# A change to a kernel

A Trainium2 kernel in Tile. Each change is traced through the code before it is run; then its result is given, and at the end why.

## The inputs

From the reference program:

~~~python
kernel_name = 'mk_gnn_resnorm_d2_gnn_r32_086d25'
~~~

The reference program's inputs, by name, type and shape:

~~~text
x: float32 [3125, 256]
src: int32 [53125]
dst: int32 [53125]
edge_attr_32: float32 [53125, 32]
edge_type_3: int32 [53125]
L0_gnn_w1q: float32 [256, 256]
L0_gnn_b1q: float32 [256]
L0_gnn_w1k: float32 [256, 256]
L0_gnn_b1k: float32 [256]
L0_gnn_w1v: float32 [256, 256]
L0_gnn_b1v: float32 [256]
L0_gnn_w1s: float32 [256, 256]
L0_gnn_b1s: float32 [256]
L0_gnn_g1: float32 [256]
L0_gnn_be1: float32 [256]
L0_gnn_w2q: float32 [256, 256]
L0_gnn_b2q: float32 [256]
L0_gnn_w2k: float32 [256, 256]
L0_gnn_b2k: float32 [256]
L0_gnn_w2v: float32 [256, 256]
L0_gnn_b2v: float32 [256]
L0_gnn_w2s: float32 [256, 256]
L0_gnn_b2s: float32 [256]
L0_gnn_g2: float32 [256]
L0_gnn_be2: float32 [256]
L1_gnn_W: float32 [3, 3, 256, 256]
L1_gnn_root: float32 [3, 256, 256]
L1_gnn_bias: float32 [3, 256]
L1_gnn_nn_w: float32 [256, 32]
L1_gnn_nn_b: float32 [256]
~~~

## The kernel

This version passes the check below. Parts that the changes do not touch are left out, as marked.

~~~python
from contextlib import ExitStack
import concourse.bass as bass
import concourse.tile as tile
from concourse import mybir
from concourse.masks import make_identity
from concourse._compat import with_exitstack
F32 = mybir.dt.float32
BF16 = mybir.dt.bfloat16
F8 = mybir.dt.float8e4
I32 = mybir.dt.int32
AF = mybir.ActivationFunctionType
OP = mybir.AluOpType
AX = mybir.AxisListType
PSUM = bass.MemoryType.PSUM
DRAM = bass.MemoryType.DRAM
P = 128
N = 3125
NT = 25
NP = NT * P
NL = N - (NT - 1) * P
D = 256
H = 4
HD = D // H
HC = HD + 1
AC = H * HC
R = 3
E = 53125
T = 416
EP = T * P
TF = E // P
TR = E - TF * P
# ... lines 32 to 34 left out
KA = 98
KB = ND * R
PADDST = KA * ND - 1
DD = 32
PW = 36
G = 8
NG = T // G
CH = 8
NCH = T // CH
ZROW = EP
BIG = 1e30
EPS = 1e-5
FP = 64
PR = T // 2
Q4 = T // 4
# ... lines 50 to 56 stand in the diff
KW = D + 1
SLACK = 2
def last_group(i, rows):
# ... lines 60 to 65 stand in the diff
        if i == len(values) or values[i] != values[first]:
            yield first, i, values[first]
            first = i
def bc(ap, axis, n):
    a = ap.unsqueeze(axis)
    shape = list(a.shape)
    shape[axis] = n
    return a.to_broadcast(shape)
def rows_of(idx):
    return bass.IndirectOffsetOnAxis(ap=idx, axis=0)
def view(t, offset, ap):
    a = t[:] if not isinstance(t, bass.AP) else t
    return bass.AP(tensor=a.tensor, offset=a.offset + offset, ap=ap)
def floor42(V, sp, v, shape, name):
    qi = sp.tile(shape, I32, name=name + "_i")
# ... lines 81 to 84 left out
    V.scalar_tensor_tensor(m, q, -float(KN), v, op0=OP.mult, op1=OP.add)
    t = sp.tile(shape, F32, name=name + "_t")
    for op, d in ((OP.is_lt, 1.0), (OP.is_ge, -1.0)):
        edge = 0.0 if op == OP.is_lt else float(KN)
        V.tensor_single_scalar(t, m, edge, op=op)
# ... lines 90 to 93 left out
def gnn_kernel(ctx: ExitStack, tc: tile.TileContext, A, out):
    nc = tc.nc
    V, S, TE, GP, SY = nc.vector, nc.scalar, nc.tensor, nc.gpsimd, nc.sync
    const = ctx.enter_context(tc.tile_pool(name="look", bufs=1))
    dram = ctx.enter_context(tc.tile_pool(name="lookd", bufs=1, space=DRAM))
    pen_d = dram.tile([FP + EP + 2 * P], F32, name="pen_rows")
    ld_d = dram.tile([EP], F32, name="ld_rows")
    kv_1 = dram.tile([NP, KV], F32, name="kv_tab1")
    ident = const.tile([P, P], F32, name="identf")
    make_identity(nc, ident)
    ones = const.tile([P, P], F32, name="oness")
    V.memset(ones, 1.0)
    src_c = const.tile([P, T], I32, name="src_c")
    nr_c = const.tile([P, T], F32, name="nr_c")
# ... lines 108 to 114 stand in the diff
    k_high = const.tile([P, Q4], F32, name="k_high")
    flag = const.tile([1, 1], I32, name="flag")
    xT = const.tile([P, 2, NP], F32, name="xT")
    nnw = const.tile([P, D], F32, name="nnwf")
    L = dict(ident=ident, nnw=nnw, ones=ones, src_c=src_c, nr_c=nr_c, kr_c=kr_c, g_off=g_off, q_row=q_row, k_off=k_off,
             g_low=g_low, g_high=g_high, k_low=k_low, k_high=k_high, pen_d=pen_d, ld_d=ld_d, kv_1=kv_1, xT=xT)
    with tc.tile_pool(name="lk", bufs=1) as sp, tc.tile_pool(name="lkw", bufs=2) as wp, \
            tc.tile_pool(name="lkps", bufs=1, space=PSUM) as ps, \
            tc.tile_pool(name="lkps2", bufs=2, space=PSUM) as ps2:
        x = sp.tile([P, NT, D], F32, name="xf")
# ... lines 125 to 128 left out
        rows = {}
        for name in ("dst", "src", "edge_type_3"):
            t = sp.tile([RB, B, P], I32, name=name + "_r")
            if name == "dst":
                GP.iota(t[:, B - 1, :].rearrange("r (a c) -> r a c", c=32), pattern=[[1, 4], [0, 32]], base=N,
# ... lines 134 to 142 left out
        w, bias = kv_weights(tc, A, 1, sp)
# ... lines 144 to 148 left out
        V.tensor_copy(d, rows["dst"])
# ... lines 150 to 155 left out
        first, last = ends[:, 0, :], ends[:, 1, :]
# ... lines 157 to 165 left out
        V.tensor_tensor(v[:, :, :P - 1], d[:, :, :P - 1], d[:, :, 1:], op=OP.subtract)
        V.tensor_reduce(worst[:RB, 0:1], v[:, :, :P - 1], AX.XY, OP.max)
        c = sp.tile([64, T], F32, name="c64")
        V.tensor_tensor(c, halves[:, 0, :], halves[:, 1, :], op=OP.subtract)
        V.tensor_reduce(worst[:64, 1:2], c, AX.X, OP.max)
        V.tensor_tensor(c[:, :T - 1], halves[:, 1, :T - 1], halves[:, 0, 1:], op=OP.subtract)
# ... lines 172 to 174 left out
        TE.transpose(wt, worst, ident)
        w1 = sp.tile([3, 1], F32, name="w1")
        V.tensor_reduce(w1, wt, AX.X, OP.max)
        wu = ps.tile([P, T], F32, name="smallps")[:1, :3]
        TE.transpose(wu, w1, ident[:3, :3])
        bad = sp.tile([1, 6], F32, name="bad")
        V.tensor_reduce(bad[:, 0:1], wu, AX.X, OP.max)
        r1 = sp.tile([1, T], F32, name="r1")
        for i, (tiles, width) in enumerate(((2, W2), (4, KN), (G, P))):
            n = T // tiles
# ... lines 185 to 191 stand in the diff
        V.tensor_tensor(ahead, first[:, G::G], ahead, op=OP.subtract)
        V.tensor_reduce(bad[:, 5:6], ahead, AX.X, OP.max)
        need = sp.tile([1, NG - 1], F32, name="need")
        least = [max([0] + [(i + 1) * m for m in (KM, P) for i in range(NT) if last_group(i, m) <= g])
                 for g in range(NG - 1)]
        for a, b, m in runs(least):
            V.memset(need[:, a:b], float(m))
        V.tensor_tensor(need, need, first[:, G::G], op=OP.subtract)
        V.tensor_reduce(bad[:, 4:5], need, AX.X, OP.max)
        lim = sp.tile([1, PR], F32, name="lim")
        for a, b, m in runs([query_blocks(g) for g in range(NG)]):
            V.memset(lim[:, 4 * a:4 * b], float(m * P - W2 if m < NT else BIG))
        V.tensor_tensor(lim, first[:, ::2], lim, op=OP.subtract)
# ... lines 205 to 227 left out
        _, dm = floor42(V, sp, d.rearrange("r b c -> r (b c)"), [RB, B * P], "d42")
# ... lines 229 to 232 left out
        V.tensor_copy(s_f, rows["src"])
        nr = sp.tile([RB, B, P], F32, name="nr")
        V.tensor_single_scalar(rows["dst"], rows["dst"], P - 1, op=OP.bitwise_and)
        V.tensor_copy(nr, rows["dst"])
        for col, u in ((src_c, s_f), (nr_c, nr), (kr_c, kr)):
# ... lines 238 to 240 left out
            V.tensor_copy(col, t)
        pid = sp.tile([P, 1], F32, name="pid")
        GP.iota(pid, pattern=[[0, 1]], base=0, channel_multiplier=1, allow_small_or_imprecise_dtypes=True)
        V.tensor_copy(q_row, first[:, ::2])
        ni = sp.tile([1, NG], I32, name="ni")
        V.tensor_single_scalar(ni, q_row[:, ::4], 7, op=OP.logical_shift_right)
        nf = sp.tile([1, NG], F32, name="nf")
        V.tensor_copy(nf, ni)
        V.tensor_scalar(g_off, nf, float(AC), None, op0=OP.mult)
# ... lines 250 to 256 stand in the diff
            t = sp.tile([P, 1], F32, name=f"pt{m}")
            for e in range(m, P, m):
                V.tensor_single_scalar(t, pid, float(e), op=OP.is_ge)
                V.scalar_tensor_tensor(pm, t, -float(m), pm, op0=OP.mult, op1=OP.add)
            b = ps.tile([P, T], F32, name="smallps")
            TE.matmul(b[:, :n], ones[:1, :], u, start=True, stop=True)
            V.tensor_scalar(low, b[:, :n], pm, None, op0=OP.is_le)
            V.tensor_scalar(high, low, -1.0, 1.0, op0=OP.mult, op1=OP.add)
        raw = sp.tile([P, 2, DD], F32, name="nnw_raw")
        SY.dma_start(raw, A["L1_gnn_nn_w"].rearrange("(k p) d -> p k d", p=P))
        t = ps2.tile([P, T], F32, name="colf")[:DD, :D]
        for k in range(2):
            TE.transpose(t[:, k * P:(k + 1) * P], raw[:, k, :], ident)
        for k in (0, 64):
            S.copy(nnw[k:k + DD, :], t)
            SY.dma_start(nnw[k + DD:k + DD + 1, :], A["L1_gnn_nn_b"].unsqueeze(0))
        for i in range(0, NT, 2):
# ... lines 274 to 281 left out
            st = wp.tile([P, 2, KV], F32, name="kvs")
            store_keys_values(tc, i, n, bias, pj, st, kv_1)
    go = nc.values_load(flag, min_val=0, max_val=1,
                        skip_runtime_bounds_check_because="the result of a comparison")
# ... lines 286 to 289 left out
def kv_weights(tc, A, n, sp):
    SY = tc.nc.sync
    w = sp.tile([P, 2, 2 * D], F32, name="wkv")
    bias = sp.tile([P, 2 * D], F32, name="bkv")
# ... lines 294 to 302 left out
def store_keys_values(tc, i, n, bias, pj, st, table):
    V, SY = tc.nc.vector, tc.nc.sync
    V.tensor_tensor(st[:, :n, :D], pj[:, :n, :D], bc(bias[:, :D], 1, n), op=OP.add)
    for u in range(n):
        v4 = st[:, u, D:].rearrange("p (h c) -> p h c", h=H)
        V.tensor_tensor(v4[:, :, :HD], pj[:, u, D:].rearrange("p (h c) -> p h c", h=H),
                        bias[:, D:].rearrange("p (h c) -> p h c", h=H), op=OP.add)
    V.memset(st[:, :n, D:].rearrange("p t (h c) -> p t h c", h=H)[:, :, :, HD:], 1.0)
    SY.dma_start(table[i * P:(i + n) * P, :].rearrange("(i p) c -> p i c", p=P), st[:, :n, :])
@with_exitstack
def sorted_edges(ctx: ExitStack, tc: tile.TileContext, A, out, L):
    nc = tc.nc
    V, S, TE, GP, SY = nc.vector, nc.scalar, nc.tensor, nc.gpsimd, nc.sync
    ident = L["ident"]
    def gather(dst, table, idx):
        return GP.indirect_dma_start(out=dst, out_offset=None, in_=table, in_offset=rows_of(idx))
    const = ctx.enter_context(tc.tile_pool(name="sc", bufs=1))
    dram = ctx.enter_context(tc.tile_pool(name="sd", bufs=1, space=DRAM))
    iota = const.tile([P, P], F32, name="iotas")
# ... lines 322 to 336 stand in the diff
    ident, iota, dram, gather, xT = L["ident"], L["iota"], L["dram"], L["gather"], L["xT"]
    scale = HD ** -0.5
    with tc.tile_pool(name="a1", bufs=1) as one, tc.tile_pool(name="kvf", bufs=6) as kp, \
            tc.tile_pool(name="a3", bufs=3) as sp, tc.tile_pool(name="a2", bufs=2) as sp2, \
            tc.tile_pool(name="qdp", bufs=2, space=PSUM) as qps, \
            tc.tile_pool(name="a1p", bufs=1, space=PSUM) as ps1, tc.manual_schedule():
        acc = one.tile([P, (NT + 1) * AC], F32, name="accf")
        al = one.tile([P, T + 2, H], F32, name="alf")
        stats = one.tile([P, 2, NT, 6], F32, name="bnst")
        neg = one.tile([G * H, G * H], F32, name="negi")
        soft = ps1.tile([P, 512], F32, name="soft")
        node = ps1.tile([P, 2, P], F32, name="nodeps")
        part = ps1.tile([P, 2, P], F32, name="partps")
        alt_p = soft[:G * H, :3 * P].rearrange("r (s e) -> r s e", s=3)
        less_p = soft[:, 3 * P:3 * P + G * H]
# ... lines 352 to 358 stand in the diff
            qw = sp.tile([P, D], F32, name="qw")
            _, at = nc.values_load_multi_w_load_instructions(
                L["q_row"][:, g * 4:g * 4 + 4], engines=[SY.engine], min_val=0, max_val=N + 3,
                skip_runtime_bounds_check_because="a pair's first dst: a node, or one of the padding's")
            for a in range(4):
                SY.dma_start(qw[a * W2:(a + 1) * W2, :], q_tab[bass.ds(at[a], W2), :])
            lds[g], qws[g] = ldb, qw
        def penalties(g):
            pn = sp.tile([G * H, 2 * P + 1], F32, name="pn")
            SY.dma_start(pn, view(L["pen_d"], g * G * P, [[P, G], [0, H], [1, 2 * P + 1]]))
            pns[g] = pn
        def rows(g, table):
            kv = kp.tile([P, G, KV], F32, name="kvg")
            for j in range(G):
                gather(kv[:, j, :], table[:, :], L["src_c"][:, g * G + j:g * G + j + 1])
            kvs[g] = kv
        def windows(g):
            oht = sp2.tile([P, 2, P], F32, name="oht")
            V.tensor_scalar(oht.rearrange("p k e -> p (k e)"), lds.pop(g), L["wid"], None, op0=OP.is_equal)
# ... lines 378 to 390 left out
        def turn(g):
            for s in range(3):
                TE.transpose(alt_p[:, s, :], al[:, g * G + s:g * G + s + G, :].rearrange("p t h -> p (t h)"), ident)
# ... lines 394 to 423 left out
        def add(g):
            if g % 4 == 0:
                tos[g // 4] = nc.values_load_multi_w_load_instructions(
                    L["g_off"][:, g:g + 4], engines=[V.engine], min_val=0, max_val=(NT - 1) * AC,
                    skip_runtime_bounds_check_because="the block of a group's first dst, at most that of the padding's")[1]
            po = pos.pop(g)
            for m, e in ((L["g_low"], 0), (L["g_high"], AC)):
                c = acc[:, bass.ds(tos[g // 4][g % 4] + e, AC)]
                V.scalar_tensor_tensor(c, po, m[:, g:g + 1], c, op0=OP.mult, op1=OP.add)
# ... lines 433 to 439 left out
        def finish(i):
            blk = slice(i * P, (i + 1) * P)
            q = {}
            def divide():
                a = acc[:, i * AC:(i + 1) * AC].rearrange("p (h c) -> p h c", h=H)
                rd = sp2.tile([P, H], F32, name="rdf")
                V.tensor_single_scalar(rd, a[:, :, HD], 1e-30, op=OP.max)
                V.reciprocal(rd, rd)
                q["a"] = sp2.tile([P, D], F32, name="naf")
                V.tensor_tensor(q["a"].rearrange("p (h c) -> p h c", h=H), a[:, :, :HD], bc(rd, 2, HD), op=OP.mult)
            def skip(p):
                for c in range(2):
                    for k in range(2):
                        TE.matmul(p[:, c, :], wqs[:, k, D + c * P:D + (c + 1) * P], xT[:, k, blk],
                                  start=(k == 0), stop=False)
                    TE.matmul(p[:, c, :], q["a"][:, c * P:(c + 1) * P], ident, start=False, stop=True)
            def keep(p):
                for c in range(2):
                    S.activation(xT[:, c, blk], p[:, c, :], AF.Identity, bias=cols[:, 0, c:c + 1])
            def stat():
                e = P if i < NT - 1 else NL
# ... lines 461 to 484 stand in the diff
                V.bn_aggr(mv[:, c, :], stats[:, c].rearrange("p i s -> p (i s)"))
            sc = one.tile([P, 2, 2], F32, name=f"sc{n}")
            S.activation(sc[:, 0, :], mv[:, :, 1], AF.Sqrt, bias=L["eps"])
            V.reciprocal(sc[:, 0, :], sc[:, 0, :])
            V.tensor_mul(sc[:, 0, :], sc[:, 0, :], cols[:, 1, :])
            V.tensor_mul(sc[:, 1, :], mv[:, :, 0], sc[:, 0, :])
            V.tensor_sub(sc[:, 1, :], cols[:, 2, :], sc[:, 1, :])
            return sc
        def normalise(sc, a, b):
            for c in range(2):
                y = xT[:, c, a:b]
                S.activation(y, y, AF.Identity, scale=sc[:, 0, c:c + 1], bias=sc[:, 1, c:c + 1])
                V.scalar_tensor_tensor(y, y, 0.1, y, op0=OP.mult, op1=OP.max)
        GP.iota(iota, pattern=[[1, P]], base=0, channel_multiplier=0, allow_small_or_imprecise_dtypes=True)
        for k in range(P // W2):
            GP.iota(L["wid"][k * W2:(k + 1) * W2, :], pattern=[[0, 1]], base=0, channel_multiplier=1,
# ... lines 501 to 503 left out
        for n in (1, 2):
# ... lines 505 to 515 left out
            else:
                w2, bias2 = kv_next
                kv_tab = dram.tile([NP, KV], F32, name="kv_tab2")
                normalise(sc, 0, 2 * P)
                for i in range(0, NT, 2):
                    m = min(2, NT - i)
                    pj = qps.tile([P, 2, 2, D], F32, name="qdf").rearrange("p a k c -> p a (k c)")
                    keys_values(tc, xT, i, m, w2, pj)
                    if i + 2 < NT:
                        normalise(sc, (i + 2) * P, min(i + 4, NT) * P)
                    if i % 8 == 0:
                        st = kp.tile([P, G, KV], F32, name="kvg")
                    store_keys_values(tc, i, m, bias2, pj, st[:, i % 8:i % 8 + m], kv_tab)
                    V.memset(acc[:, i * AC:(i + 2) * AC], 0.0)
            for g in range(2):
                rows(g, kv_tab)
            for i in range(QB):
                project_queries(i)
            for g in range(3):
                loads(n, g)
# ... lines 536 to 544 stand in the diff
                    loads(n, it + 3)
# ... lines 546 to 553 stand in the diff
                if it < NG:
                    queries(it, 1)
                    logits(it, 0)
                if 0 <= it - 4 < NG:
                    sums(it - 4)
                if 0 <= it - 2 < NG:
                    maxima(it - 2)
                if 0 <= it - 1 < NG:
                    turn(it - 1)
                if it < NG:
                    logits(it, 1)
                if 0 <= it - 2 < NG:
                    weigh(it - 2, G if it < NG else 4)
                if 0 <= it - 3 < NG:
                    nodes_of(it - 3)
                if 0 <= it - 4 < NG:
                    add(it - 4)
# ... lines 571 to 579 stand in the diff
                    keeps.append(lambda keep=keep: keep(part))
                    stat.append(f)
                elif i < NT:
                    project_queries(i)
                    i += 1
                while done < NT and it - 4 == last_group(done, P):
                    ready.append(finish(done))
                    ready[-1][0]()
                    done += 1
                if it + 1 < NG:
                    queries(it + 1, 0)
                if it + 2 < NG:
                    rows(it + 2, kv_tab)
                elif n == 2 and len(xrs) < 2:
# ... lines 594 to 614 left out
        mv = one.tile([KM, NT, 2], F32, name="mvl")
        rs = one.tile([KM, 2, NT], F32, name="rsl")
# ... lines 617 to 625 left out
        steps = [(i, min(4, NT - i)) for i in range(0, NT, 4)]
        normalise(sc, 0, 4 * KM)
        t = back(*steps[0])
        for s, (i, m) in enumerate(steps):
            if s + 1 < len(steps):
                j, k = steps[s + 1]
                normalise(sc, j * KM, (j + k) * KM)
                after = back(j, k)
            for u in range(m):
                st = sp.tile([KM, 6], F32, name="lnst")
                V.bn_stats(st, t[:KM, u, :])
                V.bn_aggr(mv[:, i + u, :], st)
            e = slice(i, i + m)
            S.activation(rs[:, 0, e], mv[:, e, 1], AF.Sqrt, bias=L["eps"][:KM])
            V.reciprocal(rs[:, 0, e], rs[:, 0, e])
            V.scalar_tensor_tensor(rs[:, 1, e], mv[:, e, 0], -1.0, rs[:, 0, e], op0=OP.mult, op1=OP.mult)
            y = xrs[i // 16][:, i % 16:i % 16 + m, :]
            for u in range(m):
                S.activation(y[:, u, :], t[:KM, u, :], AF.Identity, scale=rs[:, 0, i + u:i + u + 1],
# ... lines 645 to 820 stand in the diff
    V, S, TE, GP, SY = nc.vector, nc.scalar, nc.tensor, nc.gpsimd, nc.sync
    const = ctx.enter_context(tc.tile_pool(name="const", bufs=1))
    dram = ctx.enter_context(tc.tile_pool(name="dram", bufs=1, space=DRAM))
    def gather(dst, table, idx):
        return GP.indirect_dma_start(out=dst, out_offset=None, in_=table, in_offset=rows_of(idx))
    def scatter(table, idx, src):
        return GP.indirect_dma_start(out=table, out_offset=rows_of(idx), in_=src, in_offset=None)
    ident = const.tile([P, P], F32, name="ident")
    make_identity(nc, ident)
    iota = const.tile([P, T], F32, name="iota")
    GP.iota(iota, pattern=[[1, T]], base=0, channel_multiplier=0, allow_small_or_imprecise_dtypes=True)
    pidx = const.tile([P, 1], F32, name="pidx")
    GP.iota(pidx, pattern=[[0, 1]], base=0, channel_multiplier=1, allow_small_or_imprecise_dtypes=True)
    tcol = const.tile([RB, B], F32, name="tcol")
    GP.iota(tcol, pattern=[[RB, B]], base=0, channel_multiplier=1, allow_small_or_imprecise_dtypes=True)
    ones = const.tile([P, P], F32, name="ones")
    V.memset(ones, 1.0)
    eps = const.tile([P, 1], F32, name="eps")
    V.memset(eps, EPS)
    before = const.tile([P, P], F32, name="before")
    V.tensor_scalar(before, iota[:, :P], pidx, None, op0=OP.is_lt)
    after = const.tile([P, P], F32, name="after")
# ... lines 843 to 862 left out
    L = dict(ident=ident, iota=iota, pidx=pidx, tcol=tcol, ones=ones, eps=eps, before=before, after=after,
             src_i=src_i, dst_i=dst_i, first_k=first_k, first_d=first_d, pen_d=pen_d, last_k=last_k,
             last_d=last_d, con_k=con_k, con_d=con_d, row_k=row_k, row_d=row_d, rcnt=rcnt,
             attr_t=attr_t, part_a=part_a, part_k=part_k, h=h, dram=dram, gather=gather, scatter=scatter)
    sort_edges(tc, A, L)
    with tc.tile_pool(name="aw", bufs=1) as aw:
# ... lines 869 to 888 left out
    with tc.tile_pool(name="rw", bufs=1) as rw:
        nnw = rw.tile([DD + 1, D], F32, name="nnw")
        SY.dma_start(nnw[DD:DD + 1, :], A["L1_gnn_nn_b"].unsqueeze(0))
        with tc.tile_pool(name="nps", bufs=1, space=PSUM) as ps:
# ... lines 893 to 913 left out
def sort_edges(tc, A, L):
    nc = tc.nc
    V, S, TE, GP, SY = nc.vector, nc.scalar, nc.tensor, nc.gpsimd, nc.sync
    ident, iota, pidx, tcol, ones = (L[k] for k in ("ident", "iota", "pidx", "tcol", "ones"))
    before, after, dram = L["before"], L["after"], L["dram"]
# ... lines 919 to 922 left out
    with ExitStack() as ctx:
        sp = ctx.enter_context(tc.tile_pool(name="sort", bufs=1))
        keys = ("src", "dst", "key", "a", "b")
        col = {k: sp.tile([P, T], F32, name=k + "_col") for k in keys}
        rctx = ctx.enter_context(ExitStack())
        rp = rctx.enter_context(tc.tile_pool(name="rows", bufs=1))
        def rows(name, pad):
            t = rp.tile([RB, B, P], I32, name=name + "_rows")
            a = A[name]
            V.memset(t[:, B - 1, :], pad)
            n = (B - 1) * RB * P
            SY.dma_start(t[:, :B - 1, :], a[:n].rearrange("(b r c) -> r b c", b=B - 1, c=P))
            SY.dma_start(t[:TF - (B - 1) * RB, B - 1, :], a[n:TF * P].rearrange("(r c) -> r c", c=P))
            SY.dma_start(t[TF - (B - 1) * RB:, B - 1, :TR], a[TF * P:].unsqueeze(0))
            return t
# ... lines 938 to 940 left out
        V.tensor_copy(f["dst"], dst_r)
        V.scalar_tensor_tensor(f["key"], f["dst"], float(R), typ_r, op0=OP.mult, op1=OP.add)
        V.tensor_single_scalar(dst_r, dst_r, 5, op=OP.logical_shift_right)
# ... lines 944 to 949 left out
        with tc.tile_pool(name="sps0", bufs=2, space=PSUM) as ps:
# ... lines 951 to 956 left out
        wp = ctx.enter_context(tc.tile_pool(name="sortw", bufs=2))
        tp = ctx.enter_context(tc.tile_pool(name="sortt", bufs=2))
# ... lines 959 to 962 left out
        with tc.tile_pool(name="sps1", bufs=1, space=PSUM) as ps:
# ... lines 964 to 981 left out
        V.tensor_single_scalar(has, hist, 0.0, op=OP.is_gt)
        V.scalar_tensor_tensor(tab_s[:, 0, :], base, -float(ZROW), has, op0=OP.add, op1=OP.mult)
        V.tensor_reduce(cnt_d, hist.rearrange("p (n r) -> p n r", r=R), AX.X, OP.add)
        V.tensor_single_scalar(cnt_d, cnt_d, 0.0, op=OP.is_gt)
# ... lines 986 to 1003 left out
        with tc.tile_pool(name="sps2", bufs=2, space=PSUM) as ps:
            run = base
            for c in range(NCH):
# ... lines 1007 to 1010 left out
                ab = wp.tile([KA, CH * P], BF16, name="ab")
# ... lines 1012 to 1015 left out
                lo, hi = c * CH, min((c + 1) * CH, TF)
# ... lines 1017 to 1026 left out
                for j in range(CH):
# ... lines 1028 to 1032 left out
                    nxt = tp.tile([KA, KB], F32, name="run")
# ... lines 1034 to 1036 left out
                    V.scalar_tensor_tensor(junk, kb[:, j, :], col["key"][:, t:t + 1], before,
                                           op0=OP.is_equal, op1=OP.mult, accum_out=near[:, j:j + 1])
# ... lines 1039 to 1041 left out
                pos = wp.tile([P, CH], I32, name="pos")
                V.tensor_add(pos, near, far)
                for j in range(CH):
                    st = L["scatter"](rec[:, :], pos[:, j:j + 1], cb[:, j, :])
                    tc.declare_no_dep(st.ins, group="places", reason="a permutation's rows are distinct")
                    tc.add_to_no_dep_group("places", st.ins)
    with ExitStack() as ctx:
        sp = ctx.enter_context(tc.tile_pool(name="sorted", bufs=1))
        wp = ctx.enter_context(tc.tile_pool(name="sortedw", bufs=3))
        ps = ctx.enter_context(tc.tile_pool(name="sps3", bufs=2, space=PSUM))
        key_c = sp.tile([P, T], F32, name="key_c")
        dst_c = sp.tile([P, T], F32, name="dst_c")
        for c in range(NCH):
# ... lines 1055 to 1060 left out
            at = wp.tile([DD + 1, CH, P], F32, name="at")
# ... lines 1062 to 1070 left out
        for k, v, first, last, con in (("k", key_c, L["first_k"], L["last_k"], L["con_k"]),
                                       ("d", dst_c, L["first_d"], L["last_d"], L["con_d"])):
# ... lines 1073 to 1105 left out
def con_t(tc, L):
    nc = tc.nc
    with tc.tile_pool(name="ctps", bufs=2, space=PSUM) as ps:
# ... lines 1109 to 1114 left out
def attention(tc, n, inp, w, bias, gb, L):
    nc = tc.nc
    V, S, TE, GP, SY = nc.vector, nc.scalar, nc.tensor, nc.gpsimd, nc.sync
    ident, iota, ones, dram, h = L["ident"], L["iota"], L["ones"], L["dram"], L["h"]
    gather, scatter, part = L["gather"], L["scatter"], L["part_a"]
# ... lines 1120 to 1123 left out
    with tc.tile_pool(name="pj", bufs=3) as sp, tc.tile_pool(name="pjps", bufs=2, space=PSUM) as ps:
# ... lines 1125 to 1141 left out
    with ExitStack() as ctx:
        one = ctx.enter_context(tc.tile_pool(name="at1", bufs=1))
        end = one.tile([G * H, NG, 2], F32, name="end")
        with tc.tile_pool(name="at", bufs=2) as sp, tc.tile_pool(name="atone", bufs=1) as sp1, \
                tc.tile_pool(name="atps1", bufs=1, space=PSUM) as ps1, \
                tc.tile_pool(name="atps2", bufs=2, space=PSUM) as ps2:
            for g in range(NG):
# ... lines 1149 to 1179 left out
                for j in range(0, G, 2):
                    pp = ps2.tile([P, 2, 512], F32, name="pp")
# ... lines 1182 to 1187 left out
        with tc.tile_pool(name="fx", bufs=1) as sp, tc.tile_pool(name="fxw", bufs=2) as wp:
# ... lines 1189 to 1198 left out
            with tc.tile_pool(name="fxps", bufs=1, space=PSUM) as ps:
# ... lines 1200 to 1223 left out
            with tc.tile_pool(name="fxps2", bufs=2, space=PSUM) as ps:
                for b in range(B):
# ... lines 1226 to 1233 left out
                    st = scatter(part[:, :], L["last_d"][:, b:b + 1], la[:, b, :])
                    tc.declare_no_dep(st.ins, group=f"la{n}", reason="rows of different tiles")
                    tc.add_to_no_dep_group(f"la{n}", st.ins)
    with tc.tile_pool(name="nd", bufs=4) as sp:
# ... lines 1238 to 1246 left out
    with tc.tile_pool(name="bn", bufs=1) as sp, tc.tile_pool(name="bnw", bufs=3) as wp, \
            tc.tile_pool(name="bnps", bufs=1, space=PSUM) as ps:
# ... lines 1249 to 1271 left out
def layer_norm(tc, x, L, p=P):
    nc = tc.nc
    V, S = nc.vector, nc.scalar
    with tc.tile_pool(name="ln", bufs=1) as sp, tc.tile_pool(name="lnw", bufs=3) as wp:
        mv = sp.tile([p, NT, 2], F32, name="mv")
        for i in range(NT):
            st = wp.tile([p, 6], F32, name="st")
            V.bn_stats(st, x[:, i, :])
            V.bn_aggr(mv[:, i, :], st)
        rs = sp.tile([p, NT], F32, name="rs")
# ... lines 1282 to 1286 left out
def relational(tc, n, w, bias, nnw, L):
    nc = tc.nc
    V, S, TE, GP, SY = nc.vector, nc.scalar, nc.tensor, nc.gpsimd, nc.sync
    ident, iota, dram, h = L["ident"], L["iota"], L["dram"], L["h"]
    gather, scatter, part, attr_t = L["gather"], L["scatter"], L["part_k"], L["attr_t"]
    h_tab = dram.tile([NP, D], F32, name=f"h_tab{n}")
    for i in range(0, NT, 5):
        SY.dma_start(h_tab[i * P:(i + 5) * P, :].rearrange("(i p) c -> p i c", p=P), h[:, i:i + 5, :])
    with tc.tile_pool(name="ed", bufs=3) as sp, tc.tile_pool(name="edps", bufs=3, space=PSUM) as ps:
        for g in range(NG):
            s = slice(g * G, (g + 1) * G)
            at = sp.tile([DD + 1, G * P], F32, name="atl")
            SY.dma_start(at, attr_t[:, g * G * P:(g + 1) * G * P])
            xs = sp.tile([P, G, D], F32, name="xs")
# ... lines 1301 to 1304 left out
            for j in range(0, G, 2):
                ew = ps.tile([P, 2, D], F32, name="ew")
# ... lines 1307 to 1311 left out
            for j in range(0, G, 2):
                pp = ps.tile([P, 2, D], F32, name="ppk")
# ... lines 1314 to 1317 left out
    with tc.tile_pool(name="rf", bufs=1) as sp, tc.tile_pool(name="rfps", bufs=2, space=PSUM) as ps:
# ... lines 1319 to 1332 left out
    with tc.tile_pool(name="rn", bufs=3) as sp, tc.tile_pool(name="rnps", bufs=2, space=PSUM) as ps:
# ... lines 1334 to 1358 left out
def kernel(**inputs):
# ... lines 1360 to 1371 left out
    for i, (shape, dtype) in enumerate(_OUTS):
        dt = _mybir.dt.from_np(_np.dtype(dtype))
        outs.append(nc.dram_tensor(f"out_{i}_dram", shape, dt, kind="ExternalOutput").ap())
# ... lines 1375 to 1379 left out
~~~

## The check

Each version is built for the chip and then run in the instruction-level simulator with its race detector on. The run must end, and the outputs must be finite and agree with the reference within bounds. A version can fail by a data race, a semaphore race, a deadlock, NaN or inf, wrong values, a read of memory that it has not written, or a refusal by the build. The simulator fills memory that was never written with NaN and refuses most reads of bytes that still belong to an earlier tile. Tile gives a tile its slot at its first write; tiles of one tag take their slots in the order in which the code first writes them, while other ready work may be reordered; a deadlock over slots is found when the kernel is built. The race detector takes semaphore waits and drains, with what follows from them, as order. Queue order serves between TensorE's matmuls and transposes, except in the row-tile case below; on another engine it does not order a compute instruction's write after an earlier compute instruction's read, whatever the distance. It also counts as data races, when nothing orders them, two engines on one PSUM bank and 32-partition quadrant, reads included; two matmuls from different row tiles of one tiling mode into one bank and quadrant; and two Pool instructions in which different Q7 cores both read or both write the same 16 partitions, the cores being counted from each operand's start partition. A wait on an engine's compute instruction covers its earlier compute instructions. Most reads of SBUF or PSUM bytes last written under another tensor's name are refused, padding included.

## Change 1, to the kernel above

~~~diff
--- before.py
+++ after.py
@@ -50,7 +50,9 @@
 W2 = 32
 KV = D + AC
 QB = 4
-CLEAR = 5
+RT = 12
+KR = 3 * RT
+LAG = 3
 KN = 42
 KM = R * KN
 KT = NT * 3
@@ -60,6 +62,15 @@
     return min(NG - 1, int((E / N * rows * (i + 1) / P + SLACK) // G))
 def query_blocks(g):
     return min(NT, QB + max(0, g - 2) // 2)
+def node_steps():
+    at = []
+    for i in range(NT):
+        at.append(min(2 * last_group(i, KM) + 1 + LAG, 2 * NG))
+        if i and at[i] < 2 * NG:
+            at[i] = max(at[i], at[i - 1] + 4)
+    return at
+def ring_tiles(g):
+    return RT + sum(s < min(2 * g + LAG, 2 * NG) for s in node_steps())
 def runs(values):
     first = 0
     for i in range(1, len(values) + 1):
@@ -108,7 +119,7 @@
     kr_c = const.tile([P, T], F32, name="kr_c")
     g_off = const.tile([1, NG], I32, name="g_off")
     q_row = const.tile([1, PR], I32, name="q_row")
-    k_off = const.tile([1, Q4], I32, name="k_off")
+    k_off = const.tile([1, 2 * Q4], I32, name="k_off")
     g_low = const.tile([P, NG], F32, name="g_low")
     g_high = const.tile([P, NG], F32, name="g_high")
     k_low = const.tile([P, Q4], F32, name="k_low")
@@ -185,7 +196,7 @@
             V.tensor_tensor(r1[:, :n], last[:, tiles - 1::tiles], first[:, ::tiles], op=OP.subtract)
             V.tensor_scalar(r1[:, :n], r1[:, :n], -float(width - 1), None, op0=OP.add)
             V.tensor_reduce(bad[:, 1 + i:2 + i], r1[:, :n], AX.X, OP.max)
-        cleared = [(CLEAR + 1 + 2 * g) * KM for g in range(NG - 1)]
+        cleared = [ring_tiles(g) * KM for g in range(NG - 1)]
         ahead = sp.tile([1, NG - 1], F32, name="ahead")
         for a, b, m in runs([float(c - 2 * KN) if c < NT * KM else BIG for c in cleared]):
             V.memset(ahead[:, a:b], m)
@@ -250,7 +261,16 @@
         lo = sp.tile([1, NG], F32, name="lo")
         V.scalar_tensor_tensor(lo, nf, -float(P), first[:, ::G], op0=OP.mult, op1=OP.add)
         kq, km = floor42(V, sp, first[:, ::4], [1, Q4], "n42")
-        V.tensor_scalar(k_off, kq, float(KW), None, op0=OP.mult)
+        kn = sp.tile([1, 2, Q4], F32, name="kn")
+        ks = sp.tile([1, 2, Q4], F32, name="ks")
+        kt = sp.tile([1, 2, Q4], F32, name="kt")
+        for e in range(2):
+            V.tensor_scalar(kn[:, e, :], kq, float(e), None, op0=OP.add)
+        V.tensor_copy(ks, kn)
+        for e in range(KR, KT + 1, KR):
+            V.tensor_single_scalar(kt, kn, float(e), op=OP.is_ge)
+            V.scalar_tensor_tensor(ks, kt, -float(KR), ks, op0=OP.mult, op1=OP.add)
+        V.tensor_scalar(k_off.rearrange("o (a e) -> o e a", e=2), ks, float(KW), None, op0=OP.mult)
         for low, high, u, n, m in ((g_low, g_high, lo, NG, P), (k_low, k_high, km, Q4, KN)):
             pm = sp.tile([P, 1], F32, name=f"pm{m}")
             V.tensor_copy(pm, pid)
@@ -322,15 +342,11 @@
     wid = const.tile([P, 1], F32, name="wid")
     eps = const.tile([P, 1], F32, name="epss")
     V.memset(eps, EPS)
-    at_d = dram.tile([DD + 1, EP], F32, name="at_d")
-    L = dict(L, gather=gather, iota=iota, wid=wid, eps=eps, at_d=at_d, dram=dram)
+    ew_d = dram.tile([2 * NG, P, 4 * D], F32, name="ew_d")
+    L = dict(L, gather=gather, iota=iota, wid=wid, eps=eps, ew_d=ew_d, dram=dram)
     h_tab = dram.tile([NT * KM, D], F32, name="h_tab0")
     window_attention(tc, A, h_tab, L)
-    with tc.tile_pool(name="rx", bufs=1) as rx, tc.tile_pool(name="rwf", bufs=2) as wp:
-        h = L["xT"].rearrange("p k n -> p (k n)")[:KM].rearrange("p (i c) -> p i c", c=D)
-        acc = rx.tile([KM, KT + 2, KW], F32, name="kacc")
-        rc = rx.tile([KM, KT], F32, name="rck")
-        window_relational(tc, A, h_tab, out, h, acc, rc, L["nnw"], wp, L)
+    window_relational(tc, A, h_tab, out, L)
 def window_attention(tc, A, h_tab, L):
     nc = tc.nc
     V, S, TE, GP, SY = nc.vector, nc.scalar, nc.tensor, nc.gpsimd, nc.sync
@@ -352,7 +368,7 @@
         S.activation(neg, ident[:G * H, :G * H], AF.Copy, scale=-1.0)
         V.memset(al[:, 0, :], 0.0)
         V.memset(al[:, T + 1, :], 0.0)
-        kvs, qws, lds, pns, ohts, qds, fs, ohs, pos, tos, abs_ = ({} for _ in range(11))
+        kvs, qws, lds, pns, ohts, qds, fs, ohs, pos, tos = ({} for _ in range(10))
         def loads(n, g):
             ldb = sp.tile([P, 2 * P], F32, name="ldb")
             SY.dma_start(ldb, view(L["ld_d"], g * G * P, [[2 * P, 4], [0, W2], [1, 2 * P]]))
@@ -461,24 +477,6 @@
                 for c in range(2):
                     V.bn_stats(stats[:, c, i, :], xT[:, c, i * P:i * P + e])
             return divide, skip, keep, stat
-        def attribute_rows(g):
-            ab = sp2.tile([P, G, DD], F32, name="ab")
-            lo, m = g * G * P, min(G, TF - g * G)
-            if m < G:
-                V.memset(ab, 0.0)
-                SY.dma_start(ab[:TR, m, :], A["edge_attr_32"][TF * P:, :])
-            SY.dma_start(ab[:, :m, :], A["edge_attr_32"][lo:lo + m * P, :].rearrange("(t e) d -> e t d", e=P))
-            abs_[g] = ab
-        def turn_attributes(g):
-            ab = abs_.pop(g)
-            for k in range(2):
-                TE.transpose(node[:, k, :], ab[:, 4 * k:4 * k + 4, :].rearrange("e t d -> e (t d)"), ident)
-        def store_attributes(g):
-            at = sp2.tile([P, 2, P], F32, name="atr")
-            S.copy(at, node)
-            for t in range(4):
-                SY.dma_start(view(L["at_d"], (g * G + t) * P, [[EP, DD], [4 * P, 2], [1, P]]),
-                             at[t * DD:(t + 1) * DD])
         def norm(n):
             mv = one.tile([P, 2, 2], F32, name=f"mv{n}")
             for c in range(2):
@@ -536,9 +534,6 @@
             penalties(0)
             windows(0)
             queries(0, 0)
-            if n == 1:
-                SY.dma_start(L["at_d"][DD, :].rearrange("(p c) -> p c", p=P), bc(L["ones"][:, :T // 4], 1, 4))
-                attribute_rows(0)
             ready, keeps, stat, done, i = [], [], [], 0, QB
             for it in range(NG + 4):
                 if it + 3 < NG:
@@ -546,8 +541,6 @@
                 if it + 1 < NG:
                     penalties(it + 1)
                     windows(it + 1)
-                if n == 1 and it + 1 < NG:
-                    attribute_rows(it + 1)
                 for f in keeps:
                     f()
                 keeps = []
@@ -571,9 +564,6 @@
                 for f in stat:
                     f()
                 stat = []
-                if n == 1 and it < NG:
-                    turn_attributes(it)
-                    keeps.append(lambda g=it: store_attributes(g))
                 if ready:
                     _, skip, keep, f = ready.pop(0)
                     skip(part)
@@ -645,176 +635,216 @@
                              bias=rs[:, 1, i + u:i + u + 1])
             SY.dma_start(h_tab[i * KM:(i + m) * KM, :].rearrange("(i p) c -> p i c", p=KM), y)
             t = after
-def window_relational(tc, A, first, out, h, acc, rc, nnw, wp, L):
+def window_relational(tc, A, first, out, L):
     nc = tc.nc
     V, S, TE, GP, SY = nc.vector, nc.scalar, nc.tensor, nc.gpsimd, nc.sync
-    ident, iota, gather = L["ident"], L["iota"], L["gather"]
-    af = acc.rearrange("p k c -> p (k c)")
-    with tc.tile_pool(name="edf", bufs=3) as sp, tc.tile_pool(name="xsf", bufs=4) as xp, \
-            tc.tile_pool(name="rnf", bufs=2) as np_, \
-            tc.tile_pool(name="edpf", bufs=2, space=PSUM) as ps, \
+    ident, iota, gather, nnw, ew_d = (L[k] for k in ("ident", "iota", "gather", "nnw", "ew_d"))
+    h = L["xT"].rearrange("p k n -> p (k n)")[:KM].rearrange("p (i c) -> p i c", c=D)
+    NQ, XB, AB = 2 * NG, 6, 3
+    with tc.tile_pool(name="rx", bufs=1) as one, tc.tile_pool(name="edf", bufs=3) as sp, \
+            tc.tile_pool(name="ewf", bufs=6) as wp, tc.tile_pool(name="rnf", bufs=2) as np_, \
+            tc.tile_pool(name="edpf", bufs=3, space=PSUM) as ps, \
             tc.tile_pool(name="rnpf", bufs=1, space=PSUM) as ps1, tc.manual_schedule():
+        acc = one.tile([KM, KR, KW], F32, name="kacc")
+        af = acc.rearrange("p k c -> p (k c)")
+        rc = one.tile([KM, KT], F32, name="rck")
+        xs = one.tile([P, XB, G, KW], F32, name="xsf")
+        ab = one.tile([P, AB, G, 64], F32, name="abf")
+        ewp = ps1.tile([P, 2, 2, D], F32, name="ewp")
+        V.memset(ab, 0.0)
+        V.memset(ab[:, :, :, DD], 1.0)
+        V.memset(xs[:, :, :, D], 1.0)
+        ats, ohs, ews, pps, tos = {}, {}, {}, {}, {}
         def weights(n):
-            w = wp.tile([P, R + 1, 2, D], F32, name="rwt")
+            w = one.tile([P, R + 1, 2, D], F32, name="rwt")
             for r in range(R):
                 SY.dma_start(w[:, r], A["L1_gnn_W"][n, r].rearrange("(k p) c -> p k c", p=P))
             SY.dma_start(w[:, R], A["L1_gnn_root"][n].rearrange("(k p) c -> p k c", p=P))
-            b = wp.tile([KM, D], F32, name="rbt")
+            b = one.tile([KM, D], F32, name="rbt")
             SY.dma_start(b, A["L1_gnn_bias"][n].partition_broadcast(KM))
             return w, b
         def attributes(g):
-            at = sp.tile([P, 4, P], F32, name="atw")
-            av = L["at_d"][:, g * G * P:(g + 1) * G * P].rearrange("d (t k e) -> d k t e", k=2, e=P)
+            a, lo, m = ab[:, g % AB], g * G * P, min(G, TF - g * G)
+            if m < G:
+                SY.dma_start(a[:TR, m, :DD], A["edge_attr_32"][TF * P:, :])
+            SY.dma_start(a[:, :m, :DD], A["edge_attr_32"][lo:lo + m * P, :].rearrange("(t e) d -> e t d", e=P))
+        def turn_attributes(g):
+            t = ps1.tile([P, 4, P], F32, name="atp")
+            for a in range(4):
+                TE.transpose(t[:, a, :], ab[:, g % AB, 2 * a:2 * a + 2, :].rearrange("e k d -> e (k d)"), ident)
+            ats[g] = t
+        def keep_attributes(g):
+            at = np_.tile([P, 4, P], F32, name="atw")
+            S.copy(at, ats[g])
+            ats[g] = at
+        def edge_weights(q):
+            g, u = divmod(q, 2)
+            for a in range(2):
+                for k in range(2):
+                    r = slice(64 * k, 64 * k + DD + 1)
+                    TE.matmul(ewp[:, k, a, :], ats[g][r, 2 * u + a, :], nnw[r, :], start=True, stop=True)
+        def keep_weights(q):
+            ew = wp.tile([P, 4, D], F32, name="ewf")
             for k in range(2):
-                SY.dma_start(at[64 * k:64 * k + DD + 1], av[:, k])
-            ats[g] = at
-        def rows(n, g, table):
-            xs = xp.tile([P, G, KW], F32, name="xsf")
-            if n == 0:
-                GP.memset(xs[:, :, D:], 1.0)
+                S.copy(ew[:, k::2, :], ewp[:, k])
+            SY.dma_start(ew_d[q], ew.rearrange("p t c -> p (t c)"))
+            ews[q] = ew
+        def load_weights(q):
+            ew = wp.tile([P, 4, D], F32, name="ewf")
+            SY.dma_start(ew.rearrange("p t c -> p (t c)"), ew_d[q])
+            ews[q] = ew
+        def rows(g, table):
             for j in range(G):
-                gather(xs[:, j, :D], table[:, :], L["src_c"][:, g * G + j:g * G + j + 1])
-            xss[g] = xs
+                gather(xs[:, g % XB, j, :D], table[:, :], L["src_c"][:, g * G + j:g * G + j + 1])
         def keys(g):
             oh = sp.tile([P, G, KM], F32, name="ohkf")
             V.tensor_tensor(oh, bc(iota[:, :KM], 1, G), bc(L["kr_c"][:, g * G:(g + 1) * G], 2, KM), op=OP.is_equal)
             ohs[g] = oh
-        def edge_weights(q):
-            g, u = divmod(q, 2)
-            ew = ps.tile([P, 2, 2, D], F32, name="ewf")
-            for a in range(2):
-                for k in range(2):
-                    r = slice(64 * k, 64 * k + DD + 1)
-                    TE.matmul(ew[:, k, a, :], ats[g][r, 2 * u + a, :], nnw[r, :], start=True, stop=True)
-            ews[q] = ew
         def messages(q):
             g, u = divmod(q, 2)
-            x4 = xss[g][:, 4 * u:4 * u + 4, :D]
-            xk = x4.rearrange("p (a k) c -> p k a c", k=2)
-            V.tensor_tensor(xk, xk, ews.pop(q), op=OP.mult)
+            x4 = xs[:, g % XB, 4 * u:4 * u + 4, :D]
+            V.tensor_tensor(x4, x4, ews.pop(q), op=OP.mult)
             S.activation(x4, x4, AF.Relu)
         def products(n, q):
             g, u = divmod(q, 2)
             wide = D + (n == 0)
-            pp = ps.tile([KM, KW], F32, name="ppf")
-            for k in range(4):
-                j = 4 * u + k
-                TE.matmul(pp[:, :wide], ohs[g][:, j, :], xss[g][:, j, :wide], start=(k == 0), stop=(k == 3))
+            pp = ps.tile([P, 2 * D], F32, name="ppf")[:KM, :KW]
+            for j in range(4 * u, 4 * u + 4):
+                TE.matmul(pp[:, :wide], ohs[g][:, j, :], xs[:, g % XB, j, :wide],
+                          start=(j == 4 * u), stop=(j == 4 * u + 3))
             pps[q] = pp
         def add(n, q):
             g, u = divmod(q, 2)
             wide = D + (n == 0)
             if u == 0:
                 tos[g] = nc.values_load_multi_w_load_instructions(
-                    L["k_off"][:, g * 2:g * 2 + 2], engines=[V.engine], min_val=0, max_val=(KT - 1) * KW,
-                    skip_runtime_bounds_check_because="the block of a four's first dst, at most that of the padding's")[1]
+                    L["k_off"][:, g * 4:g * 4 + 4], engines=[V.engine], min_val=0, max_val=(KR - 1) * KW,
+                    skip_runtime_bounds_check_because="the places in the ring of a four's first block and of the next")[1]
             pp = pps.pop(q)
-            for m, e in ((L["k_low"], 0), (L["k_high"], KW)):
-                c = af[:, bass.ds(tos[g][u] + e, wide)]
+            for m, e in ((L["k_low"], 0), (L["k_high"], 1)):
+                c = af[:, bass.ds(tos[g][2 * u + e], wide)]
                 V.scalar_tensor_tensor(c, pp[:, :wide], m[:KM, q:q + 1], c, op0=OP.mult, op1=OP.add)
         def node(n, i, nxt, w, bias):
             k3 = slice(3 * i, 3 * i + 3)
+            a3 = acc[:, 3 * (i % RT):3 * (i % RT) + 3]
             q = {}
             def means():
                 if n == 0:
-                    V.tensor_single_scalar(rc[:, k3], acc[:, k3, D], 1.0, op=OP.max)
+                    V.tensor_single_scalar(rc[:, k3], a3[:, :, D], 1.0, op=OP.max)
                     V.reciprocal(rc[:, k3], rc[:, k3])
                 q["k"] = np_.tile([KM, 3, D], F32, name="mk")
-                V.tensor_tensor(q["k"], acc[:, k3, :D], bc(rc[:, k3], 2, D), op=OP.mult)
-                if n < 2:
-                    V.memset(acc[:, k3, :], 0.0)
+                V.tensor_tensor(q["k"], a3[:, :, :D], bc(rc[:, k3], 2, D), op=OP.mult)
+                V.memset(a3, 0.0)
                 q["m"] = np_.tile([P, 2, R + 1, KM], F32, name="mts")
                 if n == 2:
                     q["x"] = np_.tile([KM, D], F32, name="xres")
                     SY.dma_start(q["x"], first[i * KM:(i + 1) * KM, :])
             def turn(c):
-                t = ps1.tile([P, 4 * KM], F32, name="mtf")
+                if c and q["end"]:
+                    t = ps.tile([P, 2 * D], F32, name="ppf")
+                else:
+                    t = ps1.tile([P, 2 * D], F32, name="mtf")
                 for b in range(3):
                     TE.transpose(t[:, b * KM:(b + 1) * KM], q["k"][:, b, c * P:(c + 1) * P], ident[:KM, :KM])
-                TE.transpose(t[:, 3 * KM:], h[:, i, c * P:(c + 1) * P], ident[:KM, :KM])
+                TE.transpose(t[:, 3 * KM:4 * KM], h[:, i, c * P:(c + 1) * P], ident[:KM, :KM])
                 S.copy(q["m"][:, c, :R].rearrange("p r (b k) -> p b r k", b=3),
                        t[:, :3 * KM].rearrange("p (b r k) -> p b r k", b=3, r=R))
-                S.copy(q["m"][:, c, R], t[:, 3 * KM:])
+                S.copy(q["m"][:, c, R], t[:, 3 * KM:4 * KM])
             def product(c):
                 if c == 0:
-                    q["o"] = ps1.tile([KM, D], F32, name="opf")
-                o = q["o"]
+                    q["o"] = ps1.tile([P, 2 * D], F32, name="opf")[:KM, :D]
                 for r in range(R + 1):
-                    TE.matmul(o, q["m"][:, c, r, :], w[:, r, c, :], start=(r + c == 0), stop=(r == R and c == 1))
-                if c == 0:
+                    TE.matmul(q["o"], q["m"][:, c, r, :], w[:, r, c, :], start=(r + c == 0), stop=(r == R and c == 1))
+            def total():
+                y = h[:, i, :]
+                V.tensor_add(y, q["o"], bias)
+                if n < 2:
+                    SY.dma_start(nxt[i * KM:(i + 1) * KM, :], y)
                     return
-                V.tensor_add(h[:, i, :], o, bias)
-                if n < 2:
-                    SY.dma_start(nxt[i * KM:(i + 1) * KM, :], h[:, i, :])
-                    return
-                y = h[:, i, :]
                 V.tensor_add(y, y, q["x"])
                 st = np_.tile([KM, 6], F32, name="st")
                 V.bn_stats(st, y)
-                mv = np_.tile([KM, 2], F32, name="mvr")
-                V.bn_aggr(mv, st)
-                rs = np_.tile([KM, 1], F32, name="rsr")
-                S.activation(rs, mv[:, 1:2], AF.Sqrt, bias=L["eps"][:KM])
-                V.reciprocal(rs, rs)
-                V.tensor_scalar(y, y, mv[:, 0:1], rs, op0=OP.subtract, op1=OP.mult)
+                q["v"] = np_.tile([KM, 2], F32, name="mvr")
+                V.bn_aggr(q["v"], st)
+                q["r"] = np_.tile([KM, 1], F32, name="rsr")
+                S.activation(q["r"], q["v"][:, 1:2], AF.Sqrt, bias=L["eps"][:KM])
+            def norm():
+                y = h[:, i, :]
+                V.reciprocal(q["r"], q["r"])
+                V.tensor_scalar(y, y, q["v"][:, 0:1], q["r"], op0=OP.subtract, op1=OP.mult)
                 e = min((i + 1) * KM, N)
                 SY.dma_start(out[i * KM:e, :], y[:e - i * KM])
-            return [means, lambda: turn(0), lambda: turn(1), lambda: product(0), lambda: product(1)]
-        def start(n):
-            attributes(0)
-            attributes(1)
-            keys(0)
-            edge_weights(0)
-            edge_weights(1)
-        ats, xss, ohs, ews, pps, tos = {}, {}, {}, {}, {}, {}
-        S.memzero(acc[:, :3 * CLEAR, :])
-        start(0)
-        wb, table = weights(0), first
+            q["end"] = node_steps()[i] >= NQ - 2
+            return [means, lambda: turn(0), lambda: turn(1), lambda: product(0), lambda: product(1), total] + \
+                ([norm] if n == 2 else [])
+        for g in range(AB):
+            attributes(g)
+        for g in range(2):
+            turn_attributes(g)
+            keep_attributes(g)
+        attributes(AB)
+        turn_attributes(2)
+        keys(0)
+        for q in range(3):
+            edge_weights(q)
+            if q < 2:
+                keep_weights(q)
+        S.memzero(acc)
+        table, begin = first, node_steps()
         SY.dma_start(h, first.rearrange("(i p) c -> p i c", p=KM))
+        w, b = weights(0)
         for n in range(3):
-            w, b = wb
-            if n < 2:
-                wb = weights(n + 1)
             nxt = L["dram"].tile([NT * KM, D], F32, name=f"h_tab{n + 1}") if n < 2 else None
-            steps, i = [], 0
-            rows(n, 0, table)
-            messages(0)
-            for q in range(2 * NG):
-                g, u = divmod(q, 2)
-                if n == 0 and CLEAR + q < NT:
-                    i0 = 3 * (CLEAR + q)
-                    S.memzero(acc[:, i0:i0 + 3 if CLEAR + q < NT - 1 else KT + 2, :])
-                if u == 0:
-                    if g + 2 < NG:
-                        attributes(g + 2)
-                    if g + 1 < NG:
-                        rows(n, g + 1, table)
-                if q + 1 < 2 * NG:
-                    messages(q + 1)
-                if q:
-                    add(n, q - 1)
-                products(n, q)
+            parts = {}
+            for g in range(4):
+                rows(g, table)
+            for s in range(NQ + 1):
+                g, u = divmod(s, 2)
+                if u == 0 and g + 4 < NG:
+                    rows(g + 4, table)
+                if n == 0 and s < NQ:
+                    if u == 0 and g + 2 < NG:
+                        keep_attributes(g + 2)
+                    if s + 2 < NQ:
+                        keep_weights(s + 2)
+                elif n:
+                    if s + 4 < NQ:
+                        load_weights(s + 4)
+                if s < NQ:
+                    messages(s)
+                if s:
+                    products(n, s - 1)
+                for q in range(s - LAG, s - LAG + 1 if s < NQ else NQ):
+                    if q >= 0:
+                        add(n, q)
                 if u and g + 1 < NG:
                     keys(g + 1)
-                if q + 2 < 2 * NG:
-                    edge_weights(q + 2)
-                while i < NT and u == 0 and last_group(i, KM) < g:
-                    steps += node(n, i, nxt, w, b)
-                    i += 1
-                if steps:
-                    s = steps.pop(0)
-                    s()
-                    if s.__name__ == "means" and steps:
-                        steps.pop(0)()
-            add(n, 2 * NG - 1)
+                for f in parts.pop(s, []):
+                    f()
+                for i in range(NT):
+                    if begin[i] == s:
+                        for k, f in enumerate(node(n, i, nxt, w, b)):
+                            if k == 0:
+                                f()
+                            else:
+                                parts.setdefault(s + k, []).append(f)
+                if n == 0:
+                    if s + 3 < NQ:
+                        edge_weights(s + 3)
+                    if u and g + 3 < NG:
+                        turn_attributes(g + 3)
+                    if u and g + 4 < NG:
+                        attributes(g + 4)
+                if n < 2 and s + 4 >= NQ and s < NQ:
+                    load_weights(s + 4 - NQ)
             if n < 2:
-                start(n + 1)
-            while i < NT:
-                steps += node(n, i, nxt, w, b)
-                i += 1
-            for s in steps:
-                s()
+                keys(0)
+            for s in sorted(parts):
+                for f in parts[s]:
+                    f()
             table = nxt
+            if n < 2:
+                w, b = weights(n + 1)
 @with_exitstack
 def general(ctx: ExitStack, tc: tile.TileContext, A, out, x):
     nc = tc.nc
~~~

### Trace

1. The diff in order.
   - Constants: CLEAR goes; RT=12, KR=36, LAG=3 come in.
   - `node_steps` and `ring_tiles` are new.
   - `k_off` doubles to [1, 208], and `cleared` uses the ring.
   - The offsets are computed modulo 36 through `kn`, `ks`, `kt`.
   - DRAM `at_d` becomes `ew_d`.
   - The attribute work leaves attention.
   - `window_relational` is rewritten: ring `kacc`, one tile `xsf` with 6 places, `abf` with 3, PSUM `ewp`, `atp`, `mtf`, `opf` (bufs 1) and `ppf` (bufs 3), SBUF `ewf` (bufs 6) and `rnf` (bufs 2), and node work scheduled through `parts`.

2. Ring offsets. `kn[e] = kq + e`, and padding dst N..N+3 gives kq 74, so kn reaches 75. The loop over e = 36, 72 subtracts twice and leaves 3. `k_off` viewed as "(a e) -> e a" stores entry 2a+e. `add` loads entries 4g..4g+3 and uses `2 * u + e`, which is q = 2g+u. The largest offset is 35*257, and 257 more reaches 36*257, the end of `af`. In bounds.

3. Is a ring place cleared before reuse? Add q=2g runs at s=2g+3, after the `means` of every node with begin < 2g+3. `ring_tiles(g)` counts exactly those with `s < min(2 * g + LAG, 2 * NG)`. The `- 2 * KN` in `ahead` covers the two blocks. The high part of block 75 only adds zeros. The ring guard closes.

4. Space.
   - PSUM: `ppf` 3 banks, `ewp` (4096 bytes) 2, `atp` 1, `mtf` 1, `opf` 1. The total is 8 of 8.
   - SBUF: `kacc` 37008, `xsf` 49344, `abf` 6144, `rwt` and `rbt` 9216, `rck` 300, `ohkf` 12096, `ewf` 24576, `rnf` about 20.5K, constants about 36K. The sum is near 196K bytes; the Trainium skill's page on SBUF gives about 208 KiB usable. Fits.

5. Attributes. `ab` is zeroed and column 32 is set to 1. The DMAs write only `:DD`. The transpose of two 64-wide tiles puts attributes on rows 0..32 and 64..96, matching `nnw` at 0 and 64. `ewp[:, k, a, :]` sends row tile k to bank k only, so two row tiles never share a bank. In the last group m=7 and TR=5; the other rows of that tile keep an older group's finite data and belong only to padding edges, whose dst is at least N. `ew[:, k::2, :]` gives t=2a+k, the order `messages` wants.

6. Are producers ahead of consumers?
   - Before the loop `ewp` holds q=2. s=0 keeps 2 and writes 3; s=100 writes 103, and s=101 keeps it.
   - `turn_attributes(3)` is at s=1, its keep at s=2, and its first use q=6 at s=3.
   - `ab` place 1 is refilled by group 4 at s=1, after turn 1.
   - `xs` place (g+4)%6 last served group g-2, whose final product was at s=2g-2, before s=2g.
   - `ewf` has at most 5 live in layers 1 and 2. In layer 0 the loads 0..3 at s=100..103 join at most two live kept tiles.
   - `ppf` holds s-3, s-2 and s-1, three of three.
   
   None of these blocks.

7. Node timing. `last_group(i, 126)` with 16.734 tiles per node gives 2, 4, 6, ..., so begins are 8, 12, 16, .... At s=8, `add(5)` has just run, the last needed for group 2. A middle pair 4 steps apart: product(1) of i at s+4, total at s+5, product(0) of i+1 at s+7. One `opf` suffices there.

8. The last trip. i=22: (384.89+2)//8 = 48, begin 100. i=23: (401.625+2)//8 = 50, begin 2*50+1+3 = 104. i=24: `last_group` is 51, 106 cut to 104. The spacing line is guarded by `at[i] < 2 * NG`, so 104 gets none. Nodes 23 and 24 both begin at s=104.

9. Their parts are appended alike:
   - parts[105] has total of 22, turn(0) of 23, turn(0) of 24.
   - parts[106] has both turn(1).
   - parts[107] = product(0) of 23, product(0) of 24.
   - parts[108] = product(1) of 23, product(1) of 24.
   - parts[109] has both totals.
   
   The tail loop `for s in sorted(parts): for f in parts[s]` emits them step by step.

10. Do the turns survive? `mtf` is copied out inside each turn, and the end nodes' turn(1) uses `ppf` after all adds. `mk` and `mts` have two slots for two nodes, and node 22's `mts` was finished by product(1) at s=104, emitted before the new `means`. These hold.

11. Does `opf` survive? product(0) runs `q["o"] = ps1.tile([P, 2 * D], F32, name="opf")` in a pool of bufs=1. Node 23's tile is first written at 107 and still has to take product(1)'s matmuls at 108 and be read by `total` at 109. Node 24's first matmul at 107 needs the same slot, released only after those accesses. Under `tc.manual_schedule()`, with code order kept, TensorE reaches node 24's product(0) before node 23's product(1). The first waits for the slot; the second, behind it, is what would free it. That is a cycle, already present in layer n=0.

12. Could the scheduler lift node 23's product(1) over the blocked matmul? Ordinary Tile scheduling may reorder ready work, which would save it. The block is opened with `manual_schedule`, whose body is not shown; the name points to code order.

13. `xres` at n=2 is similar: `means` of 23 and 24 at s=104 ask for slots while node 22's is read at 105, making three of two. Only the SY queue waits for VectorE there, so hardware alone would not close a cycle, though an in-order slot allocator could refuse it.

14. Other places. `rwt` with bufs 1 is reloaded after the tail flush. Gathers of the next layer follow all `nxt` stores through tracked DRAM tiles. `ew_d` loads follow stores of the same rows. No race or unwritten read appears.

15. Weighing: arithmetic, space and steady state close. The one fault is at the tail, nodes 23 and 24 interleaved over a single `opf` slot. It does not depend on data and would be met at build. The remaining doubt is whether `manual_schedule` allows reordering. The forecast is a slot deadlock.

Verdict before the run: it deadlocks (chance of passing: 20 in 100).

### Result

The version deadlocked.

~~~text
DeadlockException: Deadlock detected!
Tile opf_19063 (needed by I-19064, InstMatmult from kernel.py::757) is waiting for a slot of tag 'opf' (without tag= or offset=, a tile's tag is its name) of pool 'rnpf' (bufs=1); all of that tag's slots are held by opf_19058.
If the tiles on a line above must be live at the same time, raise bufs= for their tag or give some of them another tag.
  line 1405, in kernel: with _tile.TileContext(nc) as tc:
~~~

## Trying a fix

Step 11 found it: opf_19063, wanted by matmul I-19064, is node 24's product(0) tile, while node 23's opf_19058 holds rnpf's only opf slot. A repair can place node 23's total first; starting node 24 two parts later does that, and also cures step 13's third live xres.

~~~diff
--- before.py
+++ after.py
@@ -824,5 +824,5 @@
                 for i in range(NT):
                     if begin[i] == s:
-                        for k, f in enumerate(node(n, i, nxt, w, b)):
+                        for k, f in enumerate(node(n, i, nxt, w, b), 2 * begin[:i].count(s)):
                             if k == 0:
                                 f()
~~~

Node 24's means moves to parts[106], after node 22's total at 105, and its product(0) to 109, behind node 23's total in the same list. So opf has one live tile and xres two. All adds precede the tail and the next layer follows it, so the ring stays ordered, and no space is added. The risk is a later fault, such as a race or wrong value, that the build failure hid. Chance of passing: 73 in 100.

The patched version passed the check.

The run confirms that placing node 23's `total` before node 24's `product(0)` removes the deadlock, and that the ring, the slots and the values then pass; the patched version was not run on a chip. The patch cures the fault. Node 24's `means` and turns move too. Taking node 24's product tile from `ppf` is another place to mend; by itself it leaves the three `xres` tiles of step 13.

## Why change 1 failed

The rule that decides is that a tile of a tag with bufs=1 must have its last access ordered before the next tile's first write. In a block whose order is kept, neither that last access nor anything it waits for may stand behind that first write on the first write's engine. Here node 23's `total` reads the tile on VectorE, but it waits for node 23's product(1), which stands behind node 24's product(0) on TensorE.

The old kernel also had one `opf` slot, but its tail `for s in steps: s()` finished one node before the next.

On a chip. The build stops while the instructions are being ordered, so no program exists and nothing reaches a chip.

The trace in hindsight. The forecast was right. Step 11 decided it, resting on the equal starts in step 8 and the part keys in step 9. Recounted: `last_group` gives 48, 50 and 51, so the starts are 100, 104 and 106 cut to 104. PSUM is 3+2+1+1+1 = 8 banks.

Step 12 rested on a guess about `manual_schedule`, whose body is not printed; the result settles that no reordering saved the case. Step 13 left open a refusal over `xres`, three tiles for two slots at `n = 2`. The patched version moves node 24's `means` behind node 22's `total`, so its pass does not settle that question.

To carry over. When per-node work is spread over steps keyed by start plus part number, and starts are capped at the end, run the last nodes by hand. Where starts lie closer together than a tile stays live, equal starts included, count the tiles live at once against the tag's bufs.
